# A change to a kernel

A Trainium2 kernel in Tile. Each change is traced through the code before it is run; then its result is given, and at the end why.

## The inputs

From the reference program:

~~~python
kernel_name = 'mk_flamingo_gated_d2_seqx_r4_74d05b'
~~~

The reference program's inputs, by name, type and shape:

~~~text
x: float32 [8, 256, 256]
ctx_512: float32 [8, 120, 128]
g_xattn: float32 [2]
g_ffn: float32 [2]
L0_xattn_Wq: float32 [256, 256]
L0_xattn_bq: float32 [256]
L0_xattn_Wk: float32 [128, 256]
L0_xattn_bk: float32 [256]
L0_xattn_Wv: float32 [128, 256]
L0_xattn_bv: float32 [256]
L0_ffn_gate_w: float32 [12, 256]
L0_ffn_expert_bias: float32 [12]
L0_ffn_w1: float32 [8, 512, 256]
L0_ffn_w2: float32 [8, 256, 512]
L1_xattn_Wq: float32 [256, 256]
L1_xattn_bq: float32 [256]
L1_xattn_Wk: float32 [128, 256]
L1_xattn_bk: float32 [256]
L1_xattn_Wv: float32 [128, 256]
L1_xattn_bv: float32 [256]
L1_xattn_Wo: float32 [256, 256]
L1_xattn_bo: float32 [256]
L1_ffn_weight: float32 [256, 256]
L1_ffn_bias: float32 [256]
~~~

## The kernel

This version passes the check below.

~~~python
import math
from contextlib import ExitStack
import concourse.bass as bass
import concourse.tile as tile
from concourse import bass_isa, mybir
from concourse.masks import make_identity
from concourse._compat import with_exitstack
F32 = mybir.dt.float32
BF16 = mybir.dt.bfloat16
I32 = mybir.dt.int32
AF = mybir.ActivationFunctionType
ALU = mybir.AluOpType
AX = mybir.AxisListType
P = 128
B, S, D = 8, 256, 256
SK, KD = 120, 128
DC = D // P
NT = 4
G = NT * P
NG = B * S // G
BG = G // S
TB = S // P
NE, NZ, DFF = 8, 4, 512
ET = NE + NZ
FC = DFF // P
H, DK = 16, 16
HC = P // DK
EPS = 1e-5
FP8_MAX = 448.0
@with_exitstack
def flamingo_gated(ctx: ExitStack, tc: tile.TileContext, a: dict, out: bass.AP):
    nc = tc.nc
    PSUM = bass.MemoryType.PSUM
    const = ctx.enter_context(tc.tile_pool(name="const", bufs=1))
    wts = ctx.enter_context(tc.tile_pool(name="wts", bufs=1))
    res = ctx.enter_context(tc.tile_pool(name="res", bufs=1))
    work = ctx.enter_context(tc.tile_pool(name="work", bufs=2))
    small = ctx.enter_context(tc.tile_pool(name="small", bufs=3))
    ps = ctx.enter_context(tc.tile_pool(name="ps", bufs=1, space=PSUM))
    first = ExitStack()
    att0 = first.enter_context(tc.tile_pool(name="att0", bufs=2))
    def big(name):
        return ps.tile([P, 2, 512], F32, tag="big", bufs=3, name=name)
    def one(name, shape=(P, 512), dtype=F32):
        return ps.tile(list(shape), dtype, tag="one", bufs=2, name=name)
    xs = []
    x_in = a["x"].rearrange("b s d -> (b s) d")
    for g in range(NG):
        xs.append(res.tile([P, NT, D], F32, name=f"x_{g}"))
    def load_x(g):
        nc.sync.dma_start(
            out=xs[g],
            in_=x_in[g * G : (g + 1) * G, :].rearrange("(c p) d -> p c d", p=P),
        )
    def load_rows(name, key, cols, pool=wts):
        n = a[key].shape[0] // P
        t = pool.tile([P, n, cols], F32, name=name, bufs=1)
        nc.sync.dma_start(out=t, in_=a[key].rearrange("(c p) e -> p c e", p=P))
        return t
    def load_col(name, key):
        t = const.tile([P, DC], F32, name=name)
        with nc.allow_non_contiguous_dma(reason="a bias of 256 words, once"):
            nc.gpsimd.dma_start(out=t, in_=a[key].rearrange("(c p) -> p c", p=P))
        return t
    def load_row(name, t, key):
        nc.gpsimd.dma_start(out=t, in_=a[key].partition_broadcast(t.shape[0]))
    load_x(0)
    ctxT = att0.tile([P, B * SK], F32, name="ctxT", bufs=1)
    nc.sync.dma_start(out=ctxT, in_=a["ctxT"])
    wk = att0.tile([P, 2, D], F32, name="wk", bufs=1)
    wv = att0.tile([P, 2, D], F32, name="wv", bufs=1)
    for i in range(2):
        nc.sync.dma_start(out=wk[:, i, :], in_=a[f"L{i}_xattn_Wk"])
        nc.sync.dma_start(out=wv[:, i, :], in_=a[f"L{i}_xattn_Wv"])
    wq0 = load_rows("wq0", "L0_xattn_Wq", D, att0)
    for g in range(1, NG):
        load_x(g)
    gate = load_rows("gate", "gate_wT", ET)
    w1, w2 = [], []
    for e in range(NE):
        t1 = wts.tile([P, DC, DFF], F32, name=f"w1_{e}")
        nc.sync.dma_start(out=t1, in_=a["w1T"][e].rearrange("(c p) f -> p c f", p=P))
        t2 = wts.tile([P, FC, D], F32, name=f"w2_{e}")
        nc.sync.dma_start(out=t2, in_=a["w2T"][e].rearrange("(c p) d -> p c d", p=P))
        w1.append(t1)
        w2.append(t2)
    wq1 = load_rows("wq1", "L1_xattn_Wq", D)
    wo1 = load_rows("wo1", "L1_xattn_Wo", D)
    wf = load_rows("wf", "ffn_wT", D)
    bq = [load_col(f"bq{i}", f"L{i}_xattn_bq") for i in range(2)]
    bk = [load_col(f"bk{i}", f"L{i}_xattn_bk") for i in range(2)]
    gt = const.tile([P, 4], F32, name="gt")
    load_row("gx", gt[:, 0:2], "g_xattn")
    load_row("gf", gt[:, 2:4], "g_ffn")
    bv = const.tile([SK, 2, D], F32, name="bv")
    for i in range(2):
        load_row("bv", bv[:, i, :], f"L{i}_xattn_bv")
    ebias = const.tile([P, ET], F32, name="ebias")
    load_row("ebias", ebias, "L0_ffn_expert_bias")
    bo = const.tile([P, D], F32, name="bo")
    load_row("bo", bo, "L1_xattn_bo")
    bf = const.tile([P, D], F32, name="bf")
    load_row("bf", bf, "L1_ffn_bias")
    ident = const.tile([P, P], F32, name="ident")
    make_identity(nc, ident)
    identb = const.tile([P, P], BF16, name="identb")
    nc.vector.tensor_copy(identb, ident)
    mhalf = const.tile([P, NT], F32, name="mhalf")
    nc.gpsimd.memset(mhalf, -0.5)
    hmask = const.tile([P, HC], F32, name="hmask")
    nc.gpsimd.memset(hmask, 1.0)
    nc.gpsimd.affine_select(
        out=hmask, in_=hmask, compare_op=ALU.is_ge, fill=0.0, base=0,
        pattern=[[-DK, HC]], channel_multiplier=1,
    )
    nc.gpsimd.affine_select(
        out=hmask, in_=hmask, compare_op=ALU.is_ge, fill=0.0, base=DK - 1,
        pattern=[[DK, HC]], channel_multiplier=-1,
    )
    place_i = const.tile([P, ET], I32, name="place_i")
    nc.gpsimd.iota(place_i, pattern=[[1, ET]], base=-ET, channel_multiplier=0)
    place = const.tile([P, ET], F32, name="place")
    nc.vector.tensor_copy(place, place_i)
    tg = const.tile([P, 4], F32, name="tg")
    nc.scalar.activation(tg, gt, AF.Tanh)
    g_x = [tg[:, 0:1], tg[:, 1:2]]
    g_f = [tg[:, 2:3], tg[:, 3:4]]
    kT = [
        pool.tile([P, DC, B * SK], F32, name=f"kT{i}", bufs=1)
        for i, pool in enumerate((att0, res))
    ]
    KN = B * SK // 2
    for i in range(2):
        for ec in range(DC):
            pk = big(f"pk_{i}_{ec}")
            for n in range(2):
                nc.tensor.matmul(
                    pk[:, n, :KN], wk[:, i, ec * P : (ec + 1) * P],
                    ctxT[:, n * KN : (n + 1) * KN], start=True, stop=True,
                )
            nc.vector.tensor_scalar(
                kT[i][:, ec, :].rearrange("p (n k) -> p n k", n=2), pk[:, :, :KN],
                bk[i][:, ec : ec + 1], None, ALU.add,
            )
    v0 = att0.tile([SK, B, D], F32, name="v0", bufs=1)
    v1 = res.tile([SK, B, H, DK + 1], F32, name="v1")
    nc.gpsimd.memset(v1[:, :, :, DK : DK + 1], 1.0)
    for b in range(B):
        pv = one(f"pv_{b}")
        nc.tensor.matmul(
            pv[:SK, :], ctxT[:, b * SK : (b + 1) * SK], wv.rearrange("p i e -> p (i e)"),
            start=True, stop=True,
        )
        nc.vector.tensor_tensor(v0[:, b, :], pv[:SK, :D], bv[:, 0, :], ALU.add)
        nc.vector.tensor_tensor(
            v1[:, b, :, 0:DK], pv[:SK, D:].rearrange("p (h k) -> p h k", h=H),
            bv[:, 1, :].rearrange("p (h k) -> p h k", h=H), ALU.add,
        )
    def layernorm(x, dst, name):
        st = small.tile([P, NT, 6], F32, tag="ln_st", name=f"st_{name}")
        mv = small.tile([P, NT, 2], F32, tag="ln_mv", name=f"mv_{name}")
        for c in range(NT):
            nc.vector.bn_stats(st[:, c, :], x[:, c, :])
            nc.vector.bn_aggr(mv[:, c, :], st[:, c, :])
        ve = small.tile([P, NT], F32, tag="ln_ve", name=f"ve_{name}")
        nc.vector.tensor_scalar(ve, mv[:, :, 1], EPS, None, ALU.add)
        rstd = small.tile([P, NT], F32, tag="ln_rs", name=f"rs_{name}")
        nc.gpsimd.tensor_tensor(rstd, ve, mhalf, ALU.pow)
        for c in range(NT):
            nc.vector.tensor_scalar(
                dst[:, c, :], x[:, c, :], mv[:, c, 0:1], rstd[:, c : c + 1],
                ALU.subtract, ALU.mult,
            )
    def transposed(src, dst, name):
        pt = big(f"pt_{name}")
        for dc in range(DC):
            for c in range(NT):
                nc.tensor.transpose(
                    pt[:, dc, c * P : (c + 1) * P], src[:, c, dc * P : (dc + 1) * P], ident
                )
        nc.scalar.copy(dst, pt)
    def queries(w, b, xT, name):
        pq = big(f"pq_{name}")
        qT = work.tile([P, DC, G], F32, tag="qT", name=f"qT_{name}", bufs=4)
        for ec in range(DC):
            for dc in range(DC):
                nc.tensor.matmul(
                    pq[:, ec, :], w[:, dc, ec * P : (ec + 1) * P], xT[:, dc, :],
                    start=(dc == 0), stop=(dc == DC - 1),
                )
            nc.scalar.activation(
                qT[:, ec, :], pq[:, ec, :], AF.Identity, bias=b[:, ec : ec + 1]
            )
        return qT
    def fp8_scale(most, name):
        al = small.tile([P, 1], F32, tag="q_all", name=f"al_{name}")
        nc.gpsimd.partition_all_reduce(al, most, P, bass_isa.ReduceOp.max)
        s = const.tile([P, 1], F32, name=f"s_{name}")
        nc.vector.tensor_scalar(al, al, 1e-12, None, ALU.max)
        nc.vector.reciprocal(s, al)
        nc.vector.tensor_scalar(s, s, FP8_MAX, FP8_MAX, ALU.mult, ALU.min)
        inv = const.tile([P, 1], F32, name=f"inv_{name}")
        nc.vector.reciprocal(inv, s)
        return s, inv
    def quantised(pool, src, s, dst, n, name):
        y = pool.tile([P, n], F32, tag="q_y", name=f"qy_{name}")
        m = pool.tile([P, n], F32, tag="q_m", name=f"qm_{name}")
        nc.vector.tensor_scalar(y, src, s, FP8_MAX, ALU.mult, ALU.min)
        nc.vector.tensor_scalar(
            m.bitcast(I32), y.bitcast(I32), 0x7F800000, None, ALU.bitwise_and
        )
        nc.vector.tensor_scalar(m, m, 2.0**-6, 1.5 * 2.0**20, ALU.max, ALU.mult)
        nc.vector.scalar_tensor_tensor(y, y, -FP8_MAX, m, ALU.max, ALU.add)
        nc.vector.tensor_tensor(dst, y, m, ALU.subtract)
    wmax = small.tile([P, 1], F32, tag="wmax", name="wmax")
    nc.vector.tensor_reduce(wmax, wf, AX.XY, ALU.max, apply_absolute_value=True)
    s_w, inv_w = fp8_scale(wmax, "w")
    wqT = const.tile([P, DC, D], BF16, name="wqT")
    quantised(
        att0, wf.rearrange("p c e -> p (c e)"), s_w, wqT.rearrange("p c e -> p (c e)"), DC * D, "w"
    )
    xnT2, gates = [], []
    def in_steps(parts):
        live, coming = [], list(parts)
        while live or coming:
            live = coming[:1] + live
            coming = coming[1:]
            live = [part for part in live if next(part, part) is not part]
    def attend0(g):
        x = xs[g]
        xn = work.tile([P, NT, D], F32, tag="xn", bufs=3, name=f"xn_{g}")
        layernorm(x, xn, f"a{g}")
        xT = work.tile([P, DC, G], F32, tag="xT", name=f"xT_{g}")
        transposed(xn, xT, f"a{g}")
        qT = queries(wq0, bq[0], xT, f"a{g}")
        sc = one(f"sc_{g}", (P, NT, SK))
        for c in range(NT):
            b = g * BG + c // TB
            for ec in range(DC):
                nc.tensor.matmul(
                    sc[:, c, :], qT[:, ec, c * P : (c + 1) * P],
                    kT[0][:, ec, b * SK : (b + 1) * SK],
                    start=(ec == 0), stop=(ec == DC - 1),
                )
        nmax = small.tile([P, NT], F32, tag="nmax", name=f"nmax_{g}")
        nc.vector.tensor_reduce(nmax, sc, AX.X, ALU.max, negate=True)
        es = att0.tile([P, NT, SK], F32, tag="es", name=f"es_{g}")
        ssum = small.tile([P, NT], F32, tag="ssum", name=f"ssum_{g}")
        for c in range(NT):
            nc.scalar.activation(
                es[:, c, :], sc[:, c, :], AF.Exp, bias=nmax[:, c : c + 1],
                accum_out=ssum[:, c : c + 1],
            )
        yield
        pe = one(f"pe_{g}", (SK, G))
        for c in range(NT):
            nc.tensor.transpose(pe[:, c * P : (c + 1) * P], es[:, c, :], ident)
        eT = att0.tile([SK, G], F32, tag="eT", name=f"eT_{g}")
        nc.vector.tensor_copy(eT, pe)
        po = big(f"po_{g}").rearrange("p n (c d) -> p (n c) d", d=D)
        for c in range(NT):
            nc.tensor.matmul(
                po[:, c, :], eT[:, c * P : (c + 1) * P], v0[:, g * BG + c // TB, :],
                start=True, stop=True,
            )
        rs = small.tile([P, NT], F32, tag="rs", name=f"rs_{g}")
        nc.vector.reciprocal(rs, ssum)
        nc.vector.tensor_scalar(rs, rs, g_x[0], None, ALU.mult)
        for c in range(NT):
            nc.vector.scalar_tensor_tensor(
                x[:, c, :], po[:, c, :], rs[:, c : c + 1], x[:, c, :], ALU.mult, ALU.add
            )
        xn = work.tile([P, NT, D], F32, tag="xn", bufs=3, name=f"xn2_{g}")
        layernorm(x, xn, f"b{g}")
        yield
        xT = res.tile([P, DC, G], F32, name=f"xnT2_{g}")
        transposed(xn, xT, f"b{g}")
        xnT2.append(xT)
        pl = one(f"pl_{g}", (P, NT, ET))
        for c in range(NT):
            for dc in range(DC):
                nc.tensor.matmul(
                    pl[:, c, :], xT[:, dc, c * P : (c + 1) * P], gate[:, dc, :],
                    start=(dc == 0), stop=(dc == DC - 1),
                )
        def t3(tag):
            return small.tile([P, NT, ET], F32, tag=tag, name=f"{tag}_{g}")
        def t2(tag):
            return small.tile([P, NT], F32, tag=tag, name=f"{tag}_{g}")
        def wide(t):
            return t.unsqueeze(2).to_broadcast([P, NT, ET])
        places = place.unsqueeze(1).to_broadcast([P, NT, ET])
        def first_max(lg, n):
            m, at = t2(f"m{n}"), t2(f"at{n}")
            eq, oh = t3(f"eq{n}"), t3(f"oh{n}")
            nc.vector.tensor_reduce(m, lg, AX.X, ALU.max)
            nc.vector.tensor_tensor(eq, lg, wide(m), ALU.is_equal)
            nc.vector.tensor_tensor(eq, eq, places, ALU.mult)
            nc.vector.tensor_reduce(at, eq, AX.X, ALU.min)
            nc.vector.tensor_tensor(oh, places, wide(at), ALU.is_equal)
            return m, oh
        lg = t3("lg")
        nc.vector.tensor_tensor(
            lg, pl, ebias.unsqueeze(1).to_broadcast([P, NT, ET]), ALU.add
        )
        m1, oh1 = first_max(lg, 1)
        lg2 = t3("lg2")
        nc.vector.scalar_tensor_tensor(lg2, oh1, -3.0e38, lg, ALU.mult, ALU.add)
        m2, oh2 = first_max(lg2, 2)
        ed, wa, wb = t2("ed"), t2("wa"), t2("wb")
        nc.vector.tensor_tensor(ed, m2, m1, ALU.subtract)
        nc.scalar.activation(ed, ed, AF.Exp)
        nc.vector.tensor_scalar(wa, ed, 1.0, None, ALU.add)
        nc.vector.reciprocal(wa, wa)
        nc.vector.tensor_scalar(wa, wa, g_f[0], None, ALU.mult)
        nc.vector.tensor_tensor(wb, ed, wa, ALU.mult)
        wt = res.tile([P, NT, ET], F32, name=f"wt_{g}")
        nc.vector.tensor_tensor(wt, oh1, wide(wa), ALU.mult)
        nc.vector.tensor_tensor(oh2, oh2, wide(wb), ALU.mult)
        nc.vector.tensor_tensor(wt, wt, oh2, ALU.add)
        wz = t2("wz")
        nc.vector.tensor_reduce(wz, wt[:, :, NE:], AX.X, ALU.add)
        gates.append(wt)
        for c in range(NT):
            nc.vector.scalar_tensor_tensor(
                x[:, c, :], xn[:, c, :], wz[:, c : c + 1], x[:, c, :], ALU.mult, ALU.add
            )
    in_steps([attend0(g) for g in range(NG)])
    first.close()
    def hidden(g, e):
        halves = []
        for f2 in range(FC // 2):
            ph = big(f"ph_{g}_{e}_{f2}")
            for j in range(2):
                f = 2 * f2 + j
                for dc in range(DC):
                    nc.tensor.matmul(
                        ph[:, j, :], w1[e][:, dc, f * P : (f + 1) * P], xnT2[g][:, dc, :],
                        start=(dc == 0), stop=(dc == DC - 1),
                    )
            hT = work.tile([P, 2, G], F32, tag="qT", name=f"hT_{g}_{e}_{f2}", bufs=4)
            nc.scalar.activation(hT, ph, AF.Silu)
            halves.append(hT)
        return halves
    def experts_out(g, e, hT):
        x = xs[g]
        for c in range(NT):
            py = one(f"py_{g}_{e}_{c}", (P, D))
            for f in range(FC):
                nc.tensor.matmul(
                    py, hT[f // 2][:, f % 2, c * P : (c + 1) * P], w2[e][:, f, :],
                    start=(f == 0), stop=(f == FC - 1),
                )
            nc.vector.scalar_tensor_tensor(
                x[:, c, :], py, gates[g][:, c, e : e + 1], x[:, c, :], ALU.mult, ALU.add
            )
    second = ExitStack()
    att1 = second.enter_context(tc.tile_pool(name="att1", bufs=2))
    amax = const.tile([P, NG], F32, name="amax")
    xn4 = []
    def attend1(g):
        x = xs[g]
        xn = work.tile([P, NT, D], F32, tag="xn", bufs=3, name=f"xn3_{g}")
        layernorm(x, xn, f"c{g}")
        xT = work.tile([P, DC, G], F32, tag="xT", name=f"xT3_{g}")
        transposed(xn, xT, f"c{g}")
        qT = queries(wq1, bq[1], xT, f"c{g}")
        kbd = {}
        for b in range(g * BG, (g + 1) * BG):
            t = att1.tile([P, DC, HC, SK], F32, tag="kbd", name=f"kbd_{b}")
            for ec in range(DC):
                nc.gpsimd.tensor_tensor(
                    t[:, ec, :, :],
                    kT[1][:, ec, b * SK : (b + 1) * SK].unsqueeze(1).to_broadcast([P, HC, SK]),
                    hmask.unsqueeze(2).to_broadcast([P, HC, SK]), ALU.mult,
                )
            kbd[b] = t
        cat = att1.tile([P, NT, D], F32, tag="cat", name=f"cat_{g}")
        def weights(c, ec):
            b = g * BG + c // TB
            sc = big(f"s3_{g}_{c}_{ec}")
            keys = kbd[b][:, ec, :, :].rearrange("p (n h) k -> p n (h k)", n=2)
            for n in range(2):
                nc.tensor.matmul(
                    sc[:, n, : HC // 2 * SK], qT[:, ec, c * P : (c + 1) * P], keys[:, n, :],
                    start=True, stop=True,
                )
            sv = sc[:, :, : HC // 2 * SK].rearrange("p n (h k) -> p n h k", k=SK)
            mx = small.tile([P, 2, HC // 2], F32, tag="mx", name=f"mx_{g}_{c}_{ec}")
            nc.vector.tensor_reduce(mx, sv, AX.X, ALU.max)
            es = att1.tile([P, HC, SK], F32, tag="es3", name=f"es3_{g}_{c}_{ec}")
            nc.vector.tensor_tensor(
                es.rearrange("p (n h) k -> p n h k", n=2), sv,
                mx.unsqueeze(3).to_broadcast([P, 2, HC // 2, SK]), ALU.subtract,
            )
            nc.scalar.activation(es, es, AF.Exp, scale=1.0 / math.sqrt(DK))
            return c, ec, es
        def turned(c, ec, es):
            pe = big(f"pe3_{g}_{c}_{ec}").rearrange("p n (h t) -> p (n h) t", t=P)
            for h in range(HC):
                nc.tensor.transpose(pe[:SK, h, :], es[:, h, :], ident)
            eT = att1.tile([SK, HC, P], F32, tag="eT3", name=f"eT3_{g}_{c}_{ec}")
            nc.scalar.copy(eT, pe[:SK])
            return c, ec, eT
        def values(c, ec, eT):
            b = g * BG + c // TB
            pa = one(f"pa_{g}_{c}_{ec}", (P, HC, DK + 1))
            for h in range(HC):
                nc.tensor.matmul(
                    pa[:, h, :], eT[:, h, :], v1[:, b, ec * HC + h, :], start=True, stop=True
                )
            rd = small.tile([P, HC], F32, tag="rd", name=f"rd_{g}_{c}_{ec}")
            nc.vector.reciprocal(rd, pa[:, :, DK])
            nc.vector.tensor_tensor(
                cat[:, c, ec * P : (ec + 1) * P].rearrange("p (h k) -> p h k", h=HC),
                pa[:, :, 0:DK], rd.unsqueeze(2).to_broadcast([P, HC, DK]), ALU.mult,
            )
        yield
        units = [(c, ec) for c in range(NT) for ec in range(DC)]
        weighed, across = [], []
        for n in range(len(units) + 2):
            if n < len(units):
                weighed.append(weights(*units[n]))
            if across:
                values(*across.pop(0))
            if 1 <= n <= len(units):
                across.append(turned(*weighed.pop(0)))
            yield
        cT = work.tile([P, DC, G], F32, tag="xT", name=f"cT_{g}")
        transposed(cat, cT, f"d{g}")
        po = big(f"po3_{g}").rearrange("p n (c d) -> p (n c) d", d=D)
        for c in range(NT):
            for dc in range(DC):
                nc.tensor.matmul(
                    po[:, c, :], cT[:, dc, c * P : (c + 1) * P], wo1[:, dc, :],
                    start=(dc == 0), stop=(dc == DC - 1),
                )
        nc.vector.tensor_tensor(
            cat, po, bo.unsqueeze(1).to_broadcast([P, NT, D]), ALU.add
        )
        nc.vector.scalar_tensor_tensor(x, cat, g_x[1], x, ALU.mult, ALU.add)
        xn4.append(xnT2[g].rearrange("p a (b d) -> p (a b) d", d=D))
        layernorm(x, xn4[g], f"d{g}")
        nc.vector.tensor_reduce(
            amax[:, g : g + 1], xn4[g], AX.XY, ALU.max, apply_absolute_value=True
        )
    waiting, beside = None, iter(())
    for g in range(NG):
        for e in range(NE):
            hT = hidden(g, e)
            if waiting:
                experts_out(*waiting)
                if waiting[0] != g:
                    beside = attend1(waiting[0])
            waiting = (g, e, hT)
            for _ in range(2):
                next(beside, None)
    experts_out(*waiting)
    in_steps([attend1(NG - 1)])
    second.close()
    ffn = ctx.enter_context(tc.tile_pool(name="ffn", bufs=2))
    xmax = small.tile([P, 1], F32, tag="xmax", name="xmax")
    nc.vector.tensor_reduce(xmax, amax, AX.X, ALU.max)
    s_x, inv_x = fp8_scale(xmax, "x")
    back = const.tile([P, 1], F32, name="back")
    nc.vector.tensor_tensor(back, inv_x, inv_w, ALU.mult)
    out_rows = out.rearrange("b s d -> (b s) d")
    for g in range(NG):
        xq = ffn.tile([P, NT, D], BF16, tag="xq", name=f"xq_{g}")
        quantised(
            ffn, xn4[g].rearrange("p c d -> p (c d)"), s_x, xq.rearrange("p c d -> p (c d)"),
            NT * D, f"x{g}",
        )
        pt = one(f"pt4_{g}", (P, DC, G), BF16)
        for dc in range(DC):
            for c in range(NT):
                nc.tensor.transpose(
                    pt[:, dc, c * P : (c + 1) * P], xq[:, c, dc * P : (dc + 1) * P], identb
                )
        xqT = ffn.tile([P, DC, G], BF16, tag="xqT", name=f"xqT_{g}")
        nc.scalar.copy(xqT, pt)
        pf = big(f"pf_{g}").rearrange("p n (c d) -> p (n c) d", d=D)
        for c in range(NT):
            for dc in range(DC):
                nc.tensor.matmul(
                    pf[:, c, :], xqT[:, dc, c * P : (c + 1) * P], wqT[:, dc, :],
                    start=(dc == 0), stop=(dc == DC - 1),
                )
        yb = ffn.tile([P, NT, D], BF16, tag="yb", name=f"yb_{g}")
        nc.vector.scalar_tensor_tensor(
            yb, pf, back, bf.unsqueeze(1).to_broadcast([P, NT, D]), ALU.mult, ALU.add
        )
        ot = work.tile([P, NT, D], F32, tag="xn", bufs=3, name=f"ot_{g}")
        nc.vector.scalar_tensor_tensor(ot, yb, g_f[1], xs[g], ALU.mult, ALU.add)
        nc.sync.dma_start(
            out=out_rows[g * G : (g + 1) * G, :].rearrange("(c p) d -> p c d", p=P), in_=ot
        )
_SAME = [
    "x", "g_xattn", "g_ffn",
    "L0_xattn_Wq", "L0_xattn_bq", "L0_xattn_Wk", "L0_xattn_bk", "L0_xattn_Wv", "L0_xattn_bv",
    "L0_ffn_expert_bias",
    "L1_xattn_Wq", "L1_xattn_bq", "L1_xattn_Wk", "L1_xattn_bk", "L1_xattn_Wv", "L1_xattn_bv",
    "L1_xattn_Wo", "L1_xattn_bo", "L1_ffn_bias",
]
def kernel(**inputs):
    import numpy as np
    import concourse.bacc as bacc
    from concourse.bass_utils import run_bass_kernel_spmd as run
    given = {n: np.asarray(v) for n, v in inputs.items()}
    arrays = {n: given[n] for n in _SAME}
    arrays["ctxT"] = given["ctx_512"].reshape(B * SK, KD).T
    arrays["gate_wT"] = given["L0_ffn_gate_w"].T
    arrays["w1T"] = given["L0_ffn_w1"].transpose(0, 2, 1)
    arrays["w2T"] = given["L0_ffn_w2"].transpose(0, 2, 1)
    arrays["ffn_wT"] = given["L1_ffn_weight"].T
    arrays = {f"in_{n}": np.ascontiguousarray(v) for n, v in arrays.items()}
    nc = bacc.Bacc("TRN2", target_bir_lowering=False, num_devices=1)
    aps = {
        n[3:]: nc.dram_tensor(n, v.shape, mybir.dt.from_np(v.dtype), kind="ExternalInput").ap()
        for n, v in arrays.items()
    }
    out = nc.dram_tensor("out", (B, S, D), F32, kind="ExternalOutput").ap()
    with tile.TileContext(nc) as tc:
        flamingo_gated(tc, aps, out)
    r = run(nc, [arrays], core_ids=[0])
    return r.results[0]["out"]
~~~

## The check

Each version is built for the chip and then run in the instruction-level simulator with its race detector on. The run must end, and the outputs must be finite and agree with the reference within bounds. A version can fail by a data race, a semaphore race, a deadlock, NaN or inf, wrong values, a read of memory that it has not written, or a refusal by the build. The simulator fills memory that was never written with NaN and refuses most reads of bytes that still belong to an earlier tile. Tile gives a tile its slot at its first write; tiles of one tag take their slots in the order in which the code first writes them, while other ready work may be reordered; a deadlock over slots is found when the kernel is built.

## Change 1, to the kernel above

~~~diff
--- before.py
+++ after.py
@@ -27,6 +27,10 @@
 HC = P // DK
 EPS = 1e-5
 FP8_MAX = 448.0
+T = B * S
+ROOM = T
+NB = (2 * T + NE * (P - 1)) // P
+FAR = 1 << 15
 @with_exitstack
 def flamingo_gated(ctx: ExitStack, tc: tile.TileContext, a: dict, out: bass.AP):
     nc = tc.nc
@@ -34,11 +38,17 @@
     const = ctx.enter_context(tc.tile_pool(name="const", bufs=1))
     wts = ctx.enter_context(tc.tile_pool(name="wts", bufs=1))
     res = ctx.enter_context(tc.tile_pool(name="res", bufs=1))
+    moe = ExitStack()
+    wexp = moe.enter_context(tc.tile_pool(name="wexp", bufs=1, side="right"))
     work = ctx.enter_context(tc.tile_pool(name="work", bufs=2))
     small = ctx.enter_context(tc.tile_pool(name="small", bufs=3))
-    ps = ctx.enter_context(tc.tile_pool(name="ps", bufs=1, space=PSUM))
+    first_ps = ExitStack()
+    ps = first_ps.enter_context(tc.tile_pool(name="ps", bufs=1, space=PSUM))
     first = ExitStack()
     att0 = first.enter_context(tc.tile_pool(name="att0", bufs=2))
+    dram = ctx.enter_context(tc.tile_pool(name="dram", bufs=1, space=bass.MemoryType.DRAM))
+    rows = dram.tile([NE * ROOM, D], F32, name="rows")
+    made = dram.tile([NB * P + T, D], F32, name="made")
     def big(name):
         return ps.tile([P, 2, 512], F32, tag="big", bufs=3, name=name)
     def one(name, shape=(P, 512), dtype=F32):
@@ -76,14 +86,17 @@
     for g in range(1, NG):
         load_x(g)
     gate = load_rows("gate", "gate_wT", ET)
-    w1, w2 = [], []
+    w1 = wexp.tile([P, NE, DC * DFF], F32, name="w1")
+    w2 = wexp.tile([P, NE, FC * D], F32, name="w2")
     for e in range(NE):
-        t1 = wts.tile([P, DC, DFF], F32, name=f"w1_{e}")
-        nc.sync.dma_start(out=t1, in_=a["w1T"][e].rearrange("(c p) f -> p c f", p=P))
-        t2 = wts.tile([P, FC, D], F32, name=f"w2_{e}")
-        nc.sync.dma_start(out=t2, in_=a["w2T"][e].rearrange("(c p) d -> p c d", p=P))
-        w1.append(t1)
-        w2.append(t2)
+        nc.sync.dma_start(
+            out=w1[:, e, :].rearrange("p (c f) -> p c f", c=DC),
+            in_=a["w1T"][e].rearrange("(c p) f -> p c f", p=P),
+        )
+        nc.sync.dma_start(
+            out=w2[:, e, :].rearrange("p (c d) -> p c d", c=FC),
+            in_=a["w2T"][e].rearrange("(c p) d -> p c d", p=P),
+        )
     wq1 = load_rows("wq1", "L1_xattn_Wq", D)
     wo1 = load_rows("wo1", "L1_xattn_Wo", D)
     wf = load_rows("wf", "ffn_wT", D)
@@ -121,6 +134,39 @@
     nc.gpsimd.iota(place_i, pattern=[[1, ET]], base=-ET, channel_multiplier=0)
     place = const.tile([P, ET], F32, name="place")
     nc.vector.tensor_copy(place, place_i)
+    def counted(name, shape, *patterns):
+        t = const.tile([P, *shape], F32, name=name)
+        ti = const.tile([P, *shape], I32, name=f"{name}_i")
+        for part, pattern, base, by in patterns:
+            nc.gpsimd.iota(ti[..., part], pattern=pattern, base=base, channel_multiplier=by)
+        nc.vector.tensor_copy(t, ti)
+        return t
+    where = counted(
+        "where", (T // P, ET),
+        (slice(0, NE), [[0, T // P], [ROOM, NE]], 0, 0),
+        (slice(NE, ET), [[P, T // P], [0, NZ]], FAR + NB * P, 1),
+    )
+    room = counted("room", (NE,), (slice(0, NE), [[ROOM, NE]], 0, 0))
+    block = counted("block", (NB,), (slice(0, NB), [[1, NB]], 0, 0))
+    block_row = counted("block_row", (NB,), (slice(0, NB), [[P, NB]], 0, 1))
+    before_f = const.tile([P, P], F32, name="before_f")
+    nc.gpsimd.memset(before_f, 1.0)
+    nc.gpsimd.affine_select(
+        out=before_f, in_=before_f, compare_op=ALU.is_ge, fill=0.0, base=-1,
+        pattern=[[1, P]], channel_multiplier=-1,
+    )
+    before = const.tile([P, P], BF16, name="before")
+    nc.vector.tensor_copy(before, before_f)
+    every = const.tile([P, P], BF16, name="every")
+    nc.gpsimd.memset(every, 1.0)
+    earlier = const.tile([P, NE, NE], F32, name="earlier")
+    nc.gpsimd.memset(earlier, 1.0)
+    nc.gpsimd.affine_select(
+        out=earlier, in_=earlier, compare_op=ALU.is_ge, fill=0.0, base=-1,
+        pattern=[[1, NE], [-1, NE]], channel_multiplier=0,
+    )
+    chosen = const.tile([P, T // P + 1, NE], BF16, name="chosen")
+    nc.gpsimd.memset(chosen[:, 0, :], 0.0)
     tg = const.tile([P, 4], F32, name="tg")
     nc.scalar.activation(tg, gt, AF.Tanh)
     g_x = [tg[:, 0:1], tg[:, 1:2]]
@@ -219,7 +265,7 @@
     quantised(
         att0, wf.rearrange("p c e -> p (c e)"), s_w, wqT.rearrange("p c e -> p (c e)"), DC * D, "w"
     )
-    xnT2, gates = [], []
+    picks, spots, shares = [], [], []
     def in_steps(parts):
         live, coming = [], list(parts)
         while live or coming:
@@ -273,9 +319,8 @@
         xn = work.tile([P, NT, D], F32, tag="xn", bufs=3, name=f"xn2_{g}")
         layernorm(x, xn, f"b{g}")
         yield
-        xT = res.tile([P, DC, G], F32, name=f"xnT2_{g}")
+        xT = work.tile([P, DC, G], F32, tag="xT", name=f"xnT2_{g}")
         transposed(xn, xT, f"b{g}")
-        xnT2.append(xT)
         pl = one(f"pl_{g}", (P, NT, ET))
         for c in range(NT):
             for dc in range(DC):
@@ -290,9 +335,10 @@
         def wide(t):
             return t.unsqueeze(2).to_broadcast([P, NT, ET])
         places = place.unsqueeze(1).to_broadcast([P, NT, ET])
+        pick = res.tile([P, NT, 2, ET], F32, name=f"pick_{g}")
         def first_max(lg, n):
             m, at = t2(f"m{n}"), t2(f"at{n}")
-            eq, oh = t3(f"eq{n}"), t3(f"oh{n}")
+            eq, oh = t3(f"eq{n}"), pick[:, :, n - 1, :]
             nc.vector.tensor_reduce(m, lg, AX.X, ALU.max)
             nc.vector.tensor_tensor(eq, lg, wide(m), ALU.is_equal)
             nc.vector.tensor_tensor(eq, eq, places, ALU.mult)
@@ -307,59 +353,196 @@
         lg2 = t3("lg2")
         nc.vector.scalar_tensor_tensor(lg2, oh1, -3.0e38, lg, ALU.mult, ALU.add)
         m2, oh2 = first_max(lg2, 2)
-        ed, wa, wb = t2("ed"), t2("wa"), t2("wb")
+        share = res.tile([P, NT, 2], F32, name=f"share_{g}")
+        ed, wa, wb = t2("ed"), share[:, :, 0], share[:, :, 1]
         nc.vector.tensor_tensor(ed, m2, m1, ALU.subtract)
         nc.scalar.activation(ed, ed, AF.Exp)
         nc.vector.tensor_scalar(wa, ed, 1.0, None, ALU.add)
         nc.vector.reciprocal(wa, wa)
         nc.vector.tensor_scalar(wa, wa, g_f[0], None, ALU.mult)
         nc.vector.tensor_tensor(wb, ed, wa, ALU.mult)
-        wt = res.tile([P, NT, ET], F32, name=f"wt_{g}")
-        nc.vector.tensor_tensor(wt, oh1, wide(wa), ALU.mult)
-        nc.vector.tensor_tensor(oh2, oh2, wide(wb), ALU.mult)
-        nc.vector.tensor_tensor(wt, wt, oh2, ALU.add)
-        wz = t2("wz")
-        nc.vector.tensor_reduce(wz, wt[:, :, NE:], AX.X, ALU.add)
-        gates.append(wt)
-        for c in range(NT):
-            nc.vector.scalar_tensor_tensor(
-                x[:, c, :], xn[:, c, :], wz[:, c : c + 1], x[:, c, :], ALU.mult, ALU.add
-            )
+        both = small.tile([P, NT, NE], BF16, tag="both", name=f"both_{g}")
+        nc.vector.tensor_tensor(both, oh1[:, :, :NE], oh2[:, :, :NE], ALU.add)
+        for c in range(NT):
+            i = g * NT + c
+            nc.vector.tensor_tensor(chosen[:, i + 1, :], chosen[:, i, :], both[:, c, :], ALU.add)
+        pr = one(f"pr_{g}", (P, NT, NE))
+        nc.tensor.matmul(pr, before, both, start=True, stop=False)
+        nc.tensor.matmul(pr, every, chosen[:, g * NT : (g + 1) * NT, :], start=False, stop=True)
+        at = where[:, g * NT : (g + 1) * NT, :]
+        nc.vector.tensor_tensor(at[:, :, :NE], at[:, :, :NE], pr, ALU.add)
+        spot = res.tile([P, NT, 2], F32, name=f"spot_{g}")
+        for k in range(2):
+            mine = t3("mine")
+            nc.vector.tensor_tensor(mine, pick[:, :, k, :], at, ALU.mult)
+            nc.vector.tensor_reduce(spot[:, :, k], mine, AX.X, ALU.add)
+        to = res.tile([P, NT, 2], I32, name=f"to_{g}")
+        nc.vector.tensor_copy(to, spot)
+        for c in range(NT):
+            for k in range(2):
+                ins = nc.gpsimd.indirect_dma_start(
+                    out=rows, out_offset=bass.IndirectOffsetOnAxis(ap=to[:, c, k : k + 1], axis=0),
+                    in_=xn[:, c, :], in_offset=None, bounds_check=NE * ROOM - 1, oob_is_err=False,
+                ).ins
+                tc.declare_no_dep(ins, group="rows", reason="each row is one pick's")
+                tc.add_to_no_dep_group("rows", ins)
+        first_row = NB * P + g * G
+        nc.sync.dma_start(
+            out=made[first_row : first_row + G, :].rearrange("(c p) d -> p c d", p=P), in_=xn
+        )
+        picks.append(pick)
+        spots.append(spot)
+        shares.append(share)
     in_steps([attend0(g) for g in range(NG)])
     first.close()
-    def hidden(g, e):
-        halves = []
-        for f2 in range(FC // 2):
-            ph = big(f"ph_{g}_{e}_{f2}")
-            for j in range(2):
-                f = 2 * f2 + j
-                for dc in range(DC):
-                    nc.tensor.matmul(
-                        ph[:, j, :], w1[e][:, dc, f * P : (f + 1) * P], xnT2[g][:, dc, :],
-                        start=(dc == 0), stop=(dc == DC - 1),
-                    )
-            hT = work.tile([P, 2, G], F32, tag="qT", name=f"hT_{g}_{e}_{f2}", bufs=4)
-            nc.scalar.activation(hT, ph, AF.Silu)
-            halves.append(hT)
-        return halves
-    def experts_out(g, e, hT):
-        x = xs[g]
-        for c in range(NT):
-            py = one(f"py_{g}_{e}_{c}", (P, D))
-            for f in range(FC):
-                nc.tensor.matmul(
-                    py, hT[f // 2][:, f % 2, c * P : (c + 1) * P], w2[e][:, f, :],
-                    start=(f == 0), stop=(f == FC - 1),
-                )
-            nc.vector.scalar_tensor_tensor(
-                x[:, c, :], py, gates[g][:, c, e : e + 1], x[:, c, :], ALU.mult, ALU.add
-            )
+    ex = moe.enter_context(tc.tile_pool(name="ex", bufs=2, side="right"))
+    def row_of(name, n=NE, dtype=F32):
+        return const.tile([P, n], dtype, name=name)
+    pc = one("pc", (P, NE))
+    nc.tensor.matmul(pc, every, chosen[:, T // P, :], start=True, stop=True)
+    count = row_of("count")
+    nc.vector.tensor_copy(count, pc)
+    filled_i = row_of("filled_i", dtype=I32)
+    nc.vector.tensor_scalar(filled_i, count, float(P - 1), None, ALU.add)
+    nc.vector.tensor_scalar(filled_i, filled_i, 7, None, ALU.arith_shift_right)
+    filled = row_of("filled")
+    nc.vector.tensor_copy(filled, filled_i)
+    start = row_of("start")
+    pairs = const.tile([P, NE, NE], F32, name="pairs")
+    nc.vector.tensor_tensor(
+        pairs, earlier, filled.unsqueeze(1).to_broadcast([P, NE, NE]), ALU.mult
+    )
+    nc.vector.tensor_reduce(start, pairs, AX.X, ALU.add)
+    end = row_of("end")
+    nc.vector.tensor_tensor(end, start, filled, ALU.add)
+    ahead, reach = row_of("ahead"), row_of("reach")
+    nc.vector.scalar_tensor_tensor(ahead, start, -float(P), room, ALU.mult, ALU.add)
+    nc.vector.scalar_tensor_tensor(reach, start, float(P), count, ALU.mult, ALU.add)
+    def of_blocks(name):
+        return const.tile([P, NB, NE], F32, name=name)
+    def experts(t):
+        return t.unsqueeze(1).to_broadcast([P, NB, NE])
+    block_e = block.unsqueeze(2).to_broadcast([P, NB, NE])
+    past, its, tmp = of_blocks("past"), of_blocks("its"), of_blocks("tmp")
+    nc.vector.tensor_tensor(past, block_e, experts(end), ALU.is_ge)
+    which = row_of("which", NB)
+    nc.vector.tensor_reduce(which, past, AX.X, ALU.add)
+    which_i = row_of("which_i", NB, I32)
+    nc.vector.tensor_scalar(which_i, which, float(NE - 1), None, ALU.min)
+    nc.vector.tensor_tensor(its, block_e, experts(start), ALU.is_ge)
+    nc.vector.tensor_tensor(its, its, past, ALU.subtract)
+    source, until = row_of("source", NB), row_of("until", NB)
+    nc.vector.tensor_tensor(tmp, its, experts(ahead), ALU.mult)
+    nc.vector.tensor_reduce(source, tmp, AX.X, ALU.add)
+    nc.vector.tensor_tensor(tmp, its, experts(reach), ALU.mult)
+    nc.vector.tensor_reduce(until, tmp, AX.X, ALU.add)
+    nc.vector.tensor_tensor(until, until, block_row, ALU.is_gt)
+    nc.vector.tensor_tensor(source, source, block_row, ALU.add)
+    nc.vector.tensor_scalar(source, source, float(FAR), None, ALU.add)
+    from_i = row_of("from_i", NB, I32)
+    nc.vector.scalar_tensor_tensor(from_i, until, -float(FAR), source, ALU.mult, ALU.add)
+    shift = row_of("shift", ET)
+    nc.vector.memset(shift[:, NE:], -float(FAR))
+    nc.vector.scalar_tensor_tensor(shift[:, :NE], start, float(P), room, ALU.mult, ALU.subtract)
+    backs = []
+    for g in range(NG):
+        moved = small.tile([P, NT, 2, ET], F32, tag="moved", name=f"moved_{g}")
+        nc.vector.tensor_tensor(
+            moved, picks[g], shift.unsqueeze(1).unsqueeze(1).to_broadcast([P, NT, 2, ET]), ALU.mult
+        )
+        by = small.tile([P, NT, 2], F32, tag="by", name=f"by_{g}")
+        nc.vector.tensor_reduce(by, moved, AX.X, ALU.add)
+        back_i = res.tile([P, NT, 2], I32, name=f"back_{g}")
+        nc.vector.tensor_tensor(back_i, by, spots[g], ALU.add)
+        backs.append(back_i)
+    NX = 4
+    xb = [ex.tile([P, D], F32, name=f"xb_{i}", bufs=1) for i in range(NX)]
+    for t in xb:
+        nc.vector.memset(t, 0.0)
+    def fetch(j):
+        nc.gpsimd.indirect_dma_start(
+            out=xb[j % NX], out_offset=None, in_=rows,
+            in_offset=bass.IndirectOffsetOnAxis(ap=from_i[:, j : j + 1], axis=0),
+            bounds_check=NE * ROOM - 1, oob_is_err=False,
+        )
+    def bank(name, tag, shape=(P, 512)):
+        return pe_.tile(list(shape), F32, tag=tag, name=name)
+    first_ps.close()
+    pe_ = moe.enter_context(tc.tile_pool(name="moe_ps", bufs=2, space=PSUM))
+    xbT, hid, hidT = {}, {}, {}
+    def turn_x(j):
+        pt = bank(f"bx_{j}", "bx", (P, DC, P))
+        for dc in range(DC):
+            nc.tensor.transpose(pt[:, dc, :], xb[j % NX][:, dc * P : (dc + 1) * P], ident)
+        xbT[j] = ex.tile([P, DC, P], F32, tag="xbT", name=f"xbT_{j}")
+        nc.vector.tensor_copy(xbT[j], pt)
+    def hidden(j):
+        e = nc.tensor.value_load(which_i[0:1, j : j + 1], min_val=0, max_val=NE - 1)
+        ph = bank(f"bh_{j}", "bh", (P, DFF))
+        for dc in range(DC):
+            nc.tensor.matmul(
+                ph, xbT[j][:, dc, :],
+                w1[:, bass.ds(e, 1), dc * DFF : (dc + 1) * DFF].rearrange("p o f -> p (o f)"),
+                start=(dc == 0), stop=(dc == DC - 1),
+            )
+        hid[j] = ex.tile([P, DFF], F32, tag="hid", name=f"hid_{j}")
+        nc.scalar.activation(hid[j], ph, AF.Silu)
+        return e
+    def turn_h(j):
+        pt = bank(f"bt_{j}", "bt", (P, FC, P))
+        for f in range(FC):
+            nc.tensor.transpose(pt[:, f, :], hid[j][:, f * P : (f + 1) * P], ident)
+        hidT[j] = ex.tile([P, FC, P], F32, tag="hidT", name=f"hidT_{j}")
+        nc.vector.tensor_copy(hidT[j], pt)
+    def result(j, e):
+        py = bank(f"by_{j}", "by", (P, D))
+        for f in range(FC):
+            nc.tensor.matmul(
+                py, hidT[j][:, f, :],
+                w2[:, bass.ds(e, 1), f * D : (f + 1) * D].rearrange("p o d -> p (o d)"),
+                start=(f == 0), stop=(f == FC - 1),
+            )
+        yb = ex.tile([P, D], F32, tag="yb", name=f"yb_{j}", bufs=3)
+        nc.scalar.copy(yb, py)
+        nc.sync.dma_start(out=made[j * P : (j + 1) * P, :], in_=yb)
+    regs = {}
+    with tc.manual_schedule(engines={mybir.EngineType.PE}):
+        for j in range(NX):
+            fetch(j)
+        turn_x(0)
+        for j in range(NB + 1):
+            if j >= 1:
+                turn_h(j - 1)
+            if j < NB:
+                regs[j] = hidden(j)
+            if j + 1 < NB:
+                turn_x(j + 1)
+                if j + 1 + NX - 1 < NB and j + NX >= NX:
+                    pass
+            if j + NX < NB:
+                fetch(j + NX)
+            if j >= 1:
+                result(j - 1, regs[j - 1])
+    moe.close()
+    ps = ctx.enter_context(tc.tile_pool(name="ps", bufs=1, space=PSUM))
+    late = ctx.enter_context(tc.tile_pool(name="late", bufs=1))
     second = ExitStack()
     att1 = second.enter_context(tc.tile_pool(name="att1", bufs=2))
     amax = const.tile([P, NG], F32, name="amax")
     xn4 = []
     def attend1(g):
         x = xs[g]
+        for c in range(NT):
+            for k in range(2):
+                y = att1.tile([P, D], F32, tag="y", name=f"y_{g}_{c}_{k}", bufs=8)
+                nc.gpsimd.indirect_dma_start(
+                    out=y, out_offset=None, in_=made,
+                    in_offset=bass.IndirectOffsetOnAxis(ap=backs[g][:, c, k : k + 1], axis=0),
+                    bounds_check=NB * P + T - 1, oob_is_err=False,
+                )
+                nc.vector.scalar_tensor_tensor(
+                    x[:, c, :], y, shares[g][:, c, k : k + 1], x[:, c, :], ALU.mult, ALU.add
+                )
         xn = work.tile([P, NT, D], F32, tag="xn", bufs=3, name=f"xn3_{g}")
         layernorm(x, xn, f"c{g}")
         xT = work.tile([P, DC, G], F32, tag="xT", name=f"xT3_{g}")
@@ -439,24 +622,12 @@
             cat, po, bo.unsqueeze(1).to_broadcast([P, NT, D]), ALU.add
         )
         nc.vector.scalar_tensor_tensor(x, cat, g_x[1], x, ALU.mult, ALU.add)
-        xn4.append(xnT2[g].rearrange("p a (b d) -> p (a b) d", d=D))
+        xn4.append(late.tile([P, NT, D], F32, name=f"xn4_{g}"))
         layernorm(x, xn4[g], f"d{g}")
         nc.vector.tensor_reduce(
             amax[:, g : g + 1], xn4[g], AX.XY, ALU.max, apply_absolute_value=True
         )
-    waiting, beside = None, iter(())
-    for g in range(NG):
-        for e in range(NE):
-            hT = hidden(g, e)
-            if waiting:
-                experts_out(*waiting)
-                if waiting[0] != g:
-                    beside = attend1(waiting[0])
-            waiting = (g, e, hT)
-            for _ in range(2):
-                next(beside, None)
-    experts_out(*waiting)
-    in_steps([attend1(NG - 1)])
+    in_steps([attend1(g) for g in range(NG)])
     second.close()
     ffn = ctx.enter_context(tc.tile_pool(name="ffn", bufs=2))
     xmax = small.tile([P, 1], F32, tag="xmax", name="xmax")
~~~

### Trace

1. Hunks in order.
- New constants: `T`=2048, `ROOM`=2048, `NB`=(4096+1016)//128=39, `FAR`=32768.
- New pools: `wexp` and later `ex` on the right side, `first_ps` around `ps`, and DRAM tiles `rows` [16384,256] and `made` [7040,256].
- `w1`/`w2` become one tile each.
- New constants `where`, `room`, `block`, `block_row`, `before`, `every`, `earlier`, `chosen`.
- In `attend0`, `xnT2` moves to tag `xT`. `pick`, `share`, `spot`, `to` replace `wt`. There are scatters to `rows` and a copy to `made`.
- A routing section builds `start`, `which_i`, `from_i`, `backs`.
- A block loop of 39 trips uses PSUM tags `bx`, `bh`, `bt`, `by`.
- `attend1` gathers `y` (8 slots), and `xn4` comes from `late`.
- The driver becomes `in_steps([attend1(g) for g in range(NG)])`.

2. Space. `w1` and `w2` take 32 KiB each, the same 64 KiB as before. `res` loses 4×4096+4×192=17152 bytes and gains about 2048. `const` gains about 9 KiB, of which `past`, `its`, `tmp` are 3744 bytes. `small` grows by about 1 KiB. The peak beside `att0` therefore shrinks. The `ex` pool needs about 17 KiB once `att0` (larger) is closed. PSUM in the block loop is 4 tags × 2 slots × 1 bank = 8 banks, opened after `first_ps.close()`. It fits.

3. Ranks. `before_f` keeps 1 where -1-p+j>=0, so column j sums the partitions below j. `chosen[:, i, :]` holds the sum of tiles before i, at most 16 per partition, exact in bf16. The matmul `start=True, stop=False` with `both`, then `start=False` with `every`, adds both parts over the same 32 columns. Token ranks per expert are unique because a token's two picks differ.

4. Indices. An expert pick gives 2048e+rank. A zero pick gives 32768+4992+token, above the bound 16383, so the scatter skips it. `shift` turns these into 128·start+rank, or 4992+token. The latter matches `first_row = NB * P + g * G`. All values are below 2^24. Every gathered row of `made` is written: 39 blocks of 128 rows plus 2048 token rows.

5. Blocks. `filled` is (count+127)>>7, and `earlier` keeps j<i, so `start` is an exclusive sum. The number of blocks is at most 39. `which` counts the ends passed and is clipped to 7. Where `until` is 0, `from_i` carries +32768 and is skipped, leaving the `xb` slot at the memset zero or finite older rows. No NaN arises, and those result rows are never gathered.

6. Do the scatters race with the fetches? Only the scatters are placed in group `rows`, and each writes distinct rows. `fetch` is outside the group, so its dependency on them remains. How the builder implements the group is not printed.

7. Block loop on PE. Trip 0: `hidden(0)`, `turn_x(1)`, `fetch(4)` into `xb[0]`, whose reader `turn_x(0)` is already traced. Trip 20: `turn_h(19)`, `hidden(20)`, `turn_x(21)`, `fetch(24)` into `xb[0]` after `turn_x(20)`, `result(19)`. Trip 39: `turn_h(38)`, `result(38)`. With two slots each, `xbT[j+1]` replaces `xbT[j-1]`, consumed by `hidden(j-1)` earlier. `hid` and `hidT` behave alike. No slot cycle appears. PE reads `which_i` from SBUF, and the index is within 0..7.

8. Closures. `big` and `one` look up `ps` when called, and it is rebound after `moe.close()`, so `attend1` uses the new pool. `bank` finds `pe_` the same way.

9. Driver of `attend1`. The removed driver advanced one `attend1` at a time: 16 `next` calls per group against 12 needed, so each group ended before the next began. `in_steps` runs `live = coming[:1] + live`, newest first. The traced order is:
- Pass 1: g0 head, writing `kbd_0`, `kbd_1`.
- Pass 2: g1 head, writing `kbd_2`, `kbd_3`; then g0 unit (0,0), `s3_0_0_0`.
- Pass 3: g2 head, writing `kbd_4`, `kbd_5`; then g1 unit (0,0), `s3_1_0_0`; then g0 unit (0,1), `s3_0_0_1`.

10. Do two groups fit in `kbd`? `t = att1.tile([P, DC, HC, SK], F32, tag="kbd", ...)` takes the pool's `bufs=2`, and one group writes two of them. `kbd_2` therefore needs the slot of `kbd_0`. With `b = g * BG + c // TB` and TB=2, `kbd_0` is read by g0's units (0,0), (0,1), (1,0), (1,1). Its slot is free only after all four.

11. Can g0's later units be reordered ahead to free it? `s3_0_0_1`, `s3_0_1_0` and `s3_0_1_1` have tag `big`. Tiles of one tag are first written in code order, and `s3_1_0_0` comes before all three. The first write of `s3_1_0_0` is the matmul whose moving operand is `keys` from `kbd[2]`. The cycle is: `s3_1_0_0` waits for `kbd_2`; `kbd_2` waits for the release of `kbd_0`; that waits for `s3_0_0_1`; and that stands behind `s3_1_0_0` in tag `big`. The three slots of `big` do not help, since the block is order and not count. Tag `es3` has the same inversion.

12. Remaining rotation. `cat` also has 2 slots for up to four live groups, with `cat_0` held until g0's tail, so it would be a second pinch. The `qT` tag has 4 slots, enough for four groups. The `y` tiles are consumed inside the head, so 8 slots suffice. `late` holds four separate `xn4` tiles.

13. Weighing. The routing arithmetic, block loop and spaces close on the printed lines. Small doubts remain about builder acceptance of the `Ellipsis` index, of the dynamic slice with rearrange, and of the no-dependency group. The `kbd`/`big` cycle does not depend on data or on timing and holds on every schedule that keeps tag order. The forecast is that the build finds a slot deadlock in layer 1's attention, with an earlier refusal the main alternative.

Verdict before the run: it deadlocks (chance of passing: 4 in 100).

### Result

The version deadlocked.

~~~text
DeadlockException: Deadlock detected!
Tile kbd_2_2715 (needed by I-2716, InstTensorTensor from kernel.py::555) is waiting for a slot of tag 'kbd' of pool 'att1' (bufs=2); all of that tag's slots are held by kbd_0_2630, kbd_1_2633.
If the tiles on a line above must be live at the same time, raise bufs= for their tag or give some of them another tag.
  line 694, in kernel: with tile.TileContext(nc) as tc:
~~~

## Trying a fix

Steps 10 and 11 found this fault. Tile kbd_2_2715, needed by I-2716, is group 1's first; the holders kbd_0_2630 and kbd_1_2633 are group 0's pair, filling bufs=2. The staggered driver puts s3_1_0_0 ahead of group 0's remaining readers.

~~~diff
--- before.py
+++ after.py
@@ -628,5 +628,6 @@
             amax[:, g : g + 1], xn4[g], AX.XY, ALU.max, apply_absolute_value=True
         )
-    in_steps([attend1(g) for g in range(NG)])
+    for g in range(NG):
+        in_steps([attend1(g)])
     second.close()
     ffn = ctx.enter_context(tc.tile_pool(name="ffn", bufs=2))
~~~

Each group now writes all its s3, es3 and cat tiles before the next group writes kbd, so kbd_0 and kbd_1 are released without anything from group 1. No tile grows, so no space is added, and the second pinch on cat closes too. The remaining risk is a fault that the deadlock hid: the no-dependency group between scatters and fetches, the indirect transfers, or the expert index held in a register. Chance of passing: 77 in 100.

The patched version passed the check.

The run confirms that finishing one group's generator before the next starts removes the cycle, and that the routing, scatters and block loop pass the check. The patched version was not run on a chip. The patch cures the fault. It gives up the staggering of groups in layer 1's attention; a driver with at most two groups live and four `kbd` slots could be another place to mend.

## Why change 1 failed

Rule, from the stated slot discipline: tiles of one tag are first written in code order, so a slot's release must not stand, in another tag, behind a tile that needs that slot. The message shows the held slots; the `big` link is read from the code.

The `kbd` line is the starting kernel's. There the driver finished one group's `attend1` before it began the next, and the last group ran alone.

On a chip. The build stops while the instructions are being ordered, so no program exists and nothing reaches a chip.

The trace in hindsight. The forecast was right, by the right cause. Steps 9 to 11 decided it, and they hold when recounted: newest-first order, two `kbd` tiles per group on two slots, and the `big` order that blocks the release. One count in step 1 is false: the block loop, `for j in range(NB + 1)`, runs 40 trips over 39 blocks, as trip 39 in step 7 shows. Step 2 puts the growth of `small` too high: `moved`, `by`, `mine` and `both` add 2016 bytes in three slots each, and the tags removed give back more than 1152, so the net is well under 1 KiB. The forecast rests on neither.

Step 12's second pinch, `cat` on two slots, follows from change 1's staggered order: `cat_2` would come before g0's tail. Step 6 rested on an unprinted group mechanism, and step 13 doubted the builder's acceptance of three forms. The patched version keeps those lines and passes, so none of them is a fault for the check.

To carry over. When a driver of generators is changed so that several are live at once, count each tag's tiles across the live generators. Then check whether the reads that free a slot stand, in another shared tag, behind a tile that needs that slot.
